# A change to a kernel

A Trainium2 kernel in raw Bass. Each change is traced through the code before it is run; then its result is given, and at the end why.

## The inputs

The reference program's inputs, by name, type and shape:

~~~text
x: float32 [384, 1024]
src: int32 [12288]
dst: int32 [12288]
edge_type_5: int32 [12288]
L0_gnn_edge_type_weights: float32 [4]
L0_gnn_wq: float32 [1024, 1024]
L0_gnn_bq: float32 [1024]
L0_gnn_wk: float32 [1024, 1024]
L0_gnn_bk: float32 [1024]
L0_gnn_wv: float32 [1024, 1024]
L0_gnn_bv: float32 [1024]
L0_gnn_wiq: float32 [1024, 1024]
L0_gnn_biq: float32 [1024]
L0_gnn_wik: float32 [1024, 1024]
L0_gnn_bik: float32 [1024]
L0_gnn_wiv: float32 [1024, 1024]
L0_gnn_biv: float32 [1024]
L0_gnn_wo: float32 [1024, 1024]
L0_gnn_bo: float32 [1024]
L0_mix_wq: float32 [1024, 1024]
L0_mix_wk: float32 [1024, 1024]
L0_mix_wv: float32 [1024, 1024]
L0_mix_wo: float32 [1024, 1024]
L0_mix_bo: float32 [1024]
L0_ffn_expert_sel: float32 [32, 1024]
L0_ffn_keys: float32 [32, 1024, 512]
L0_ffn_values: float32 [32, 512, 1024]
~~~

## The kernel

This version passes the check below. Parts that the changes do not touch are left out, as marked.

~~~python
from contextlib import ExitStack
import concourse.bass as bass
from concourse import mybir
F32 = mybir.dt.float32
FR = mybir.dt.float32r
BF16 = mybir.dt.bfloat16
F16 = mybir.dt.float16
I32 = mybir.dt.int32
U32 = mybir.dt.uint32
ACT = mybir.ActivationFunctionType
ALU = mybir.AluOpType
AX_X = mybir.AxisListType.X
P = 128
N = 384
NT = N // P
D = 1024
DC = D // P
H = 16
HD = D // H
E = 12288
EC = E // P
LAYERS = EC // 2
NE = 32
ES = 512
EF = ES // P
TOPK = 4
HALF = 512
SLOTS_MAX = (N * TOPK) // P + NE - 1
SLOTS = SLOTS_MAX + 3
FAR = 4096.0
NEG = -1.0e30
EPS_LN = 1e-5
EPS_MIX = 1e-6
RAW = 4
SUB = 4
LEAD = 3
PROJ = [("mq", "F"), ("mk", "T"), ("mv", "T"), ("v", "F"), ("mo", "T"), ("q", "F"), ("v2", "T"),
        ("q2", "F"), ("k", "F"), ("k2", "F"), ("o", "T")]
CHUNKS = 4 * len(PROJ)
SUBS = 2 * CHUNKS
CONSTS = ["ident", "after", "ones", "pair", "iota", "iotah", "layer", "own"]
# ... lines 42 to 47 left out
    jobs, bank, signalled, sub, at = {}, 0, 0, 0, 0
# ... lines 49 to 66 left out
def gps_layer_kernel(nc, x, src, dst, typ, etw, W, cols, rows, selT, keys, values, C, xt_dram, y_dram, out):
# ... lines 68 to 70 left out
    with ctx:
        def sb(name, shape, dt):
            return ctx.enter_context(nc.sbuf_tensor(name, shape, dt))
        def sem(name):
            return ctx.enter_context(nc.semaphore(name))
        arena0 = (nc.sbuf_base + 31) // 32 * 32
        arena = sb("arena", [P, 3 * 6144 + 3 * 3072], F32)
        def at(name, shape, dt, off):
            return nc.alloc_sbuf_tensor_at(name, shape, dt, offset=arena0 + off)
        KB = 1024
        A0, A1, A2, F0, F1, F2 = 0, 24 * KB, 48 * KB, 72 * KB, 84 * KB, 96 * KB
# ... lines 82 to 102 left out
        xgTh, xgTl = at("xgTh", [P, DC, P], FR, A0), at("xgTl", [P, DC, P], FR, A0 + 4 * KB)
        hTh, hTl = at("hTh", [P, EF, P], FR, A0 + 8 * KB), at("hTl", [P, EF, P], FR, A0 + 10 * KB)
        xg = at("xg", [P, D], F32, A0 + 12 * KB)
        ysb = at("ysb", [P, D], F32, A0 + 16 * KB)
        hsb = at("hsb", [P, ES], F32, A0 + 20 * KB)
        yk = at("yk", [P, TOPK, D], F32, A1)
        xt = at("xt", [P, NT, D], F32, F0)
        xtT = at("xtT", [P, DC, N], F32, F1)
        route = A2
# ... lines 112 to 121 left out
        small = at("small", [P, 8, NE], F32, route + 15360)
        pos = at("pos", [P, 4, NT * TOPK], F32, route + 16384)
        tabf = at("tabf", [P, 3, SLOTS], F32, route + 17408)
        gidx, pidx = at("gidx", [P, SLOTS], I32, route + 18 * KB), at("pidx", [P, SLOTS], I32, route + 18 * KB + 256)
        acc = sb("acc", [P, NT, D], F32)
        raw = sb("raw", [P, RAW, 4, HALF], F32)
        wh = sb("wh", [P, SUB, 2, HALF], FR)
        wl = sb("wl", [P, SUB, 2, HALF], FR)
        mask = sb("mask", [P, NT, N], F32)
        etmp = sb("etmp", [P, 2, HALF], F32)
        biv_b = sb("biv_b", [P, D], F32)
        cst = {n: sb("c_" + n, list(C[n].shape), C[n].dtype) for n in CONSTS}
        ident, after, ones = cst["ident"], cst["after"], cst["ones"]
# ... lines 135 to 146 left out
        gcol, pcol = sb("gcol", [P, 1], I32), sb("pcol", [P, 1], I32)
        slotx = sb("slotx", [P, SLOTS], I32)
        slots = sb("slots", [P, 1], I32)
        ps = [ctx.enter_context(nc.psum_tensor(f"ps{b}", [P, 512], F32)) for b in range(8)]
        s_x = sem("s_x")
        s_const = sem("s_const")
        s_load = [sem(f"s_load{r}") for r in range(RAW)]
        s_hi = sem("s_hi")
        s_lo = sem("s_lo")
        s_used = sem("s_used")
# ... lines 157 to 162 left out
        s_pch = sem("s_pch")
# ... lines 164 to 174 left out
        s_t = sem("s_t")
# ... lines 176 to 180 left out
        s_xt = sem("s_xt")
        s_xtd = sem("s_xtd")
# ... lines 183 to 186 left out
        s_g = sem("s_g")
        s_xT = sem("s_xT")
# ... lines 189 to 192 left out
        s_hhi = sem("s_hhi")
        s_hlo = sem("s_hlo")
        s_ye0, s_ye1 = sem("s_ye0"), sem("s_ye1")
        s_sc = sem("s_sc")
        s_scd = sem("s_scd")
        s_end = sem("s_end")
        s_yl = sem("s_yl")
        s_fin = sem("s_fin")
# ... lines 201 to 205 left out
        MEMBERS_READY = DC + 2 + 2 * NT + 1 + NT * TOPK + 1
        POS_READY = MEMBERS_READY + 1 + NT + 3 + NT + NT * TOPK + 5
# ... lines 208 to 232 left out
        def link_q(dve, ins, count):
            ins.then_inc(s_dq, 1)
            dve.wait_ge(s_dq, count)
        def edge_mask(link):
            link(nc.vector.copy_predicated(vcode[:, :, :], cellw[:, :, :].bitcast(U32), cellw[:, :, :]))
            link(nc.vector.tensor_single_scalar(cellw[:, :, :].bitcast(I32), vcode[:, :, :].bitcast(I32), 23, ALU.logical_shift_right))
            link(nc.vector.tensor_single_scalar(cellw[:, :, :].bitcast(I32), cellw[:, :, :].bitcast(I32), 3, ALU.bitwise_and))
            link(nc.vector.tensor_copy(mask[:, :, :], cellw[:, :, :].bitcast(I32)))
            link(nc.vector.tensor_scalar(cellw[:, :, :], mask[:, :, :], 0.0, w4[:, 4, 0:1], ALU.is_equal, ALU.mult))
            for k in range(1, 4):
                link(nc.vector.tensor_scalar(mt[:, :, :], mask[:, :, :], float(k), w4[:, 4, k:k + 1], ALU.is_equal, ALU.mult))
                link(nc.vector.tensor_tensor(cellw[:, :, :], cellw[:, :, :], mt[:, :, :], ALU.add))
            link(nc.vector.memset(mask[:, :, :], NEG))
            for t in range(NT):
                link(nc.vector.tensor_scalar(mt[:, t, :], cst["iota"][:, :], cst["own"][:, 2 * NT * TOPK + t:2 * NT * TOPK + t + 1],
                                             None, ALU.is_equal))
            link(nc.vector.tensor_copy(mti[:, :, :], mt[:, :, :]))
            link(nc.vector.tensor_scalar(mt[:, :, :], mt[:, :, :], 0.0, w4[:, 4, 3:4], ALU.mult, ALU.add))
            link(nc.vector.copy_predicated(mask[:, :, :], mti[:, :, :], mt[:, :, :]))
            link(nc.vector.copy_predicated(mask[:, :, :], vcode[:, :, :].bitcast(U32), cellw[:, :, :]))
# ... lines 253 to 318 left out
        def load_done(c):
            return 16 * (c // RAW + 1)
        @block.sync
        def _(sp):
            for t in range(NT):
                sp.dma_start(acc[:, t, :], x[t * P:(t + 1) * P, :]).then_inc(s_x, 16)
            for c in range(CHUNKS):
                if c >= RAW:
                    sp.wait_ge(s_lo, 2 * (c - RAW + 1))
                n = PROJ[c // 4][0]
                sp.dma_start(raw[:, c % RAW, :, :], W[n][c % 4]).then_inc(s_load[c % RAW], 16)
            def expert_chunk(src_ap, e, half, r, free):
                sp.wait_ge(s_lo, free)
                sp.dma_start(raw[:, r, :, :], src_ap[bass.ds(e, 1), half].rearrange("a p k n -> p (a k) n"))\
                    .then_inc(s_load[r], 16)
            sp.wait_ge(s_tab, 1)
            n_slots = sp.value_load(slots[0:1, 0:1], min_val=1, max_val=SLOTS_MAX)
            e0 = sp.value_load(slotx[0:1, 0:1], min_val=0, max_val=NE - 1)
            for half in range(2):
                c = CHUNKS + half
                expert_chunk(keys, e0, half, c % RAW, 2 * (c - RAW + 1))
            with sp.Fori(0, n_slots) as i:
                e1 = sp.value_load(slotx[0:1, bass.ds(i + 1, 1)], min_val=0, max_val=NE - 1)
                for half in range(2):
                    c = CHUNKS + 2 + half
                    expert_chunk(keys, e1, half, c % RAW, 2 * (c - RAW + 1) + 8 * i)
                ei_ = sp.value_load(slotx[0:1, bass.ds(i, 1)], min_val=0, max_val=NE - 1)
                for half in range(2):
                    c = CHUNKS + 4 + half
                    expert_chunk(values, ei_, half, c % RAW, 2 * (c - RAW + 1) + 8 * i)
            e2 = sp.value_load(slotx[0:1, bass.ds(n_slots + 1, 1)], min_val=0, max_val=NE - 1)
            for half in range(2):
                c = CHUNKS + 2 + half
                expert_chunk(keys, e2, half, c % RAW, 2 * (c - RAW + 1) + 8 * n_slots)
            sp.wait_ge(s_end, 1)
            for t in range(NT):
                if t:
                    sp.wait_ge(s_fin, t)
                sp.dma_start(yk[:, :, :], y_dram.rearrange("(k t p) d -> t p k d", k=TOPK, t=NT)[t]).then_inc(s_yl, 16)
            for t in range(NT):
                sp.wait_ge(s_fin, t + 1)
                sp.dma_start(out[t * P:(t + 1) * P, :], acc[:, t, :]).then_inc(s_out, 16)
            sp.wait_ge(s_out, 16 * NT)
        @block.gpsimd
        def _(pool):
            pool.wait_ge(s_const, 16 * n_const)
            pool.wait_ge(s_xn, NT)
            for t in range(NT):
                nc.gpsimd.tensor_tensor(acc[:, t, :], acc[:, t, :], bo_b[:, :], ALU.add).then_inc(s_pch, 1)
                pool.wait_ge(s_pch, t + 1)
            for t in range(NT):
                nc.gpsimd.tensor_tensor(acc[:, t, :], acc[:, t, :], mbo_b[:, :], ALU.add).then_inc(s_bias, 1)
            def pool_wait(s, value):
                pool.wait_ge(s, value)
                pool.sem_inc(s_seen, 1)
            def gather(s, count):
                nc.gpsimd.tensor_copy(gcol[:, :], gidx[:, bass.ds(s, 1)]).then_inc(s_pch, 1)
                pool_wait(s_pch, count)
                nc.gpsimd.indirect_dma_start(xg[:, :], None, xt_dram, bass.IndirectOffsetOnAxis(gcol[:, :].bitcast(U32), 0),
                                             bounds_check=N - 1, oob_is_err=False).then_inc(s_g, 16)
            pool.wait_ge(s_xtd, 16 * NT)
            nc.gpsimd.memset(xg[:, :], 0.0).then_inc(s_pch, 1)
            pool.wait_ge(s_tab, 1)
            n_slots = pool.value_load(slots[0:1, 0:1], min_val=1, max_val=SLOTS_MAX)
            pool.sem_inc(s_scd, 1)
            gather(0, NT + 2)
            pool.wait_ge(s_xT, 1)
            gather(1, NT + 3)
            with pool.Fori(0, n_slots) as i:
                pool_wait(s_xT, i + 2)
                gather(i + 2, 2 * i + NT + 4)
                nc.gpsimd.tensor_copy(pcol[:, :], pidx[:, bass.ds(i, 1)]).then_inc(s_pch, 1)
                pool_wait(s_pch, 2 * i + NT + 5)
                pool_wait(s_ye1, i + 2)
                nc.gpsimd.indirect_dma_start(y_dram, bass.IndirectOffsetOnAxis(pcol[:, :].bitcast(U32), 0), ysb[:, :], None,
                                             bounds_check=TOPK * N - 1, oob_is_err=False).then_inc(s_sc, 16)
                pool.wait_ge(s_sc, 16 * i + 16)
                pool.sem_inc(s_scd, 1)
                pool_wait(s_g, 16 * i + 48)
            pool.sem_inc(s_end, 1)
        @block.scalar
        def _(act):
# ... lines 401 to 414 left out
            def link(ins):
                chain[0] += 1
                ins.then_inc(s_ach, 1)
                act.wait_ge(s_ach, chain[0])
# ... lines 419 to 427 left out
            def bank_of(j, b):
                return ps[4 * j["set"] + b]
# ... lines 430 to 470 left out
            for t in range(NT):
                act.wait_ge(s_xt, t + 1)
                act.dma_start(xt_dram[t * P:(t + 1) * P, :], xt[:, t, :]).then_inc(s_xtd, 16)
            act.wait_ge(s_r, 1)
            nc.scalar.activation(gates[:, :, :], ps[0][:, 0:NT * NE].rearrange("p (t e) -> p t e", e=NE), ACT.Exp,
                                 scale=-1.0).then_inc(s_ra, 1)
            def split_expert(k, i):
                s = SUBS + k
                c = s // 2
                act.wait_ge(s_load[c % RAW], load_done(c) + 16 * i)
                act.wait_ge(s_used, s - SUB + 1 + 8 * i)
                nc.scalar.activation(wh[:, s % SUB], raw[:, c % RAW, 2 * (s % 2):2 * (s % 2) + 2, :], ACT.Copy)\
                    .then_inc(s_hi, 1)
            def x_hi(count):
                act.wait_ge(s_xT, count)
                for b in range(2):
                    ins = nc.scalar.activation(xgTh[:, 4 * b:4 * b + 4, :], ps[2 + b][:, :].rearrange("p (c t) -> p c t", t=P), ACT.Copy)
                ins.then_inc(s_xhi, 1)
            def h_out(used, s):
                act.wait_ge(s_used, used)
                nc.scalar.activation(hsb[:, :], ps[0][:, :], ACT.Relu, scale=tabf[:, 2, bass.ds(s, 1)]).then_inc(s_h, 1)
            def h_hi(count):
                act.wait_ge(s_hT, count)
                nc.scalar.activation(hTh[:, :, :], ps[1][:, :].rearrange("p (c t) -> p c t", t=P), ACT.Copy).then_inc(s_hhi, 1)
            act.wait_ge(s_tab, 1)
            n_slots = act.value_load(slots[0:1, 0:1], min_val=1, max_val=SLOTS_MAX)
            for k in range(3):
                split_expert(k, 0)
            x_hi(1)
            for k in range(3, 4 + LEAD):
                split_expert(k, 0)
            act.wait_ge(s_used, SUBS + 4)
            x_hi(2)
            h_out(SUBS + 4, 0)
            h_hi(1)
            with act.Fori(0, n_slots) as i:
                for k in range(4 + LEAD, 4 + LEAD + 2):
                    split_expert(k, i)
                h_out(SUBS + 8 + 8 * i, i + 1)
                split_expert(4 + LEAD + 2, i)
                x_hi(i + 3)
                for k in range(4 + LEAD + 3, 4 + LEAD + 6):
                    split_expert(k, i)
                act.wait_ge(s_used, SUBS + 12 + 8 * i)
                h_hi(i + 2)
                for k in range(4 + LEAD + 6, 4 + LEAD + 8):
                    split_expert(k, i)
        @block.vector
        def _(dve):
            chain = [0]
            def link(ins):
                chain[0] += 1
                ins.then_inc(s_dch, 1)
                dve.wait_ge(s_dch, chain[0])
            done = [0]
            def split(upto):
                for s in range(done[0], min(upto, SUBS)):
                    dve.wait_ge(s_hi, s + 1)
                    nc.vector.tensor_tensor(wl[:, s % SUB], raw[:, (s // 2) % RAW, 2 * (s % 2):2 * (s % 2) + 2, :],
                                            wh[:, s % SUB].bitcast(F32), ALU.subtract).then_inc(s_lo, 1)
                done[0] = max(done[0], min(upto, SUBS))
            def norms(out_tile, done_sem):
                for t in range(NT):
                    for k in range(2):
                        link(nc.vector.bn_stats(stats[:, t, k, :], acc[:, t, k * 512:(k + 1) * 512]))
                    link(nc.vector.bn_aggr(mv2[:, t, 0:2], stats[:, t, :, :].rearrange("p a b -> p (a b)")))
                v, y, z = mv2[:, :, 1], mv2[:, :, 2], mv2[:, :, 3]
                link(nc.vector.tensor_scalar(v, v, EPS_LN, None, ALU.add))
                link(nc.vector.tensor_single_scalar(z.bitcast(I32), v.bitcast(I32), 1, ALU.logical_shift_right))
                link(nc.vector.tensor_scalar(y.bitcast(I32), z.bitcast(I32), -1.0, float(0x5F3759DF), ALU.mult, ALU.add))
                for _ in range(3):
                    link(nc.vector.tensor_tensor(z, y, y, ALU.mult))
                    link(nc.vector.tensor_tensor(z, z, v, ALU.mult))
                    link(nc.vector.tensor_scalar(z, z, -0.5, 1.5, ALU.mult, ALU.add))
                    link(nc.vector.tensor_tensor(y, y, z, ALU.mult))
                for t in range(NT):
                    nc.vector.tensor_scalar(out_tile[:, t, :], acc[:, t, :], mv2[:, t, 0:1], mv2[:, t, 2:3],
                                            ALU.subtract, ALU.mult).then_inc(done_sem, 1)
# ... lines 549 to 566 left out
            for name in order:
# ... lines 568 to 666 left out
                if name == "o1":
                    dve.wait_ge(s_free, j["first"] + j["banks"] + att_units)
            norms(xt, s_xt)
            for b in range(8):
                dve.wait_ge(s_t, H * NT + b + 1)
                nc.vector.tensor_copy(xtT[:, b, :], ps[b][:, 0:N]).then_inc(s_rv, 1)
            rv = [8]
            def rlink(ins):
                rv[0] += 1
                ins.then_inc(s_rv, 1)
                dve.wait_ge(s_rv, rv[0])
# ... lines 678 to 694 left out
            rlink(nc.vector.tensor_scalar(small[:, 1, :], tot, 0.5, None, ALU.is_gt))
# ... lines 696 to 727 left out
            rlink(nc.vector.tensor_copy(slots[:, :], small[:, 3, NE - 1:NE]))
            dve.wait_ge(s_r, 2 + NT * TOPK)
            tab = ps[2][:, 0:3 * SLOTS].rearrange("p (m s) -> p m s", s=SLOTS)
            rlink(nc.vector.tensor_scalar(gidx[:, :], tab[:, 0, :], -1.0, FAR, ALU.mult, ALU.add))
            rlink(nc.vector.tensor_scalar(pidx[:, :], tab[:, 1, :], -1.0, FAR, ALU.mult, ALU.add))
            nc.vector.tensor_copy(tabf[:, 2, :], tab[:, 2, :]).then_inc(s_tab, 1)
            def split_expert(k, i):
                s = SUBS + k
                dve.wait_ge(s_hi, s + 1 + 8 * i)
                nc.vector.tensor_tensor(wl[:, s % SUB], raw[:, (s // 2) % RAW, 2 * (s % 2):2 * (s % 2) + 2, :],
                                        wh[:, s % SUB].bitcast(F32), ALU.subtract).then_inc(s_lo, 1)
            def x_lo(count):
                dve.wait_ge(s_xhi, count)
                for b in range(2):
                    ins = nc.vector.tensor_tensor(xgTl[:, 4 * b:4 * b + 4, :], ps[2 + b][:, :].rearrange("p (c t) -> p c t", t=P),
                                                  xgTh[:, 4 * b:4 * b + 4, :].bitcast(F32), ALU.subtract)
                ins.then_inc(s_xlo, 1)
            def h_lo(count):
                dve.wait_ge(s_hhi, count)
                nc.vector.tensor_tensor(hTl[:, :, :], ps[1][:, :].rearrange("p (c t) -> p c t", t=P),
                                        hTh[:, :, :].bitcast(F32), ALU.subtract).then_inc(s_hlo, 1)
            dve.wait_ge(s_tab, 1)
            n_slots = dve.value_load(slots[0:1, 0:1], min_val=1, max_val=SLOTS_MAX)
            dve.sem_inc(s_ye0, 1)
            dve.sem_inc(s_ye1, 1)
            for k in range(3):
                split_expert(k, 0)
            x_lo(1)
            for k in range(3, 4 + LEAD):
                split_expert(k, 0)
            x_lo(2)
            h_lo(1)
            with dve.Fori(0, n_slots) as i:
                for k in range(4 + LEAD, 4 + LEAD + 3):
                    split_expert(k, i)
                x_lo(i + 3)
                for k in range(4 + LEAD + 3, 4 + LEAD + 5):
                    split_expert(k, i)
                dve.wait_ge(s_used, SUBS + 10 + 8 * i)
                dve.wait_ge(s_scd, i + 1)
                nc.vector.tensor_copy(ysb[:, 0:HALF], ps[4][:, :]).then_inc(s_ye0, 1)
                split_expert(4 + LEAD + 5, i)
                dve.wait_ge(s_ye0, i + 2)
                h_lo(i + 2)
                nc.vector.tensor_copy(ysb[:, HALF:D], ps[5][:, :]).then_inc(s_ye1, 1)
                for k in range(4 + LEAD + 6, 4 + LEAD + 8):
                    split_expert(k, i)
            for t in range(NT):
                dve.wait_ge(s_yl, 16 * (t + 1))
                for k in range(TOPK):
                    ins = nc.vector.tensor_tensor(acc[:, t, :], acc[:, t, :], yk[:, k, :], ALU.add)
# ... lines 779 to 782 left out
        def _(pe):
            def mm3(o, ah, al, bh_, bl_, start, stop):
                nc.tensor.matmul(o, ah, bh_, start=start, stop=False)
                nc.tensor.matmul(o, ah, bl_, start=False, stop=False)
                return nc.tensor.matmul(o, al, bh_, start=False, stop=stop)
# ... lines 788 to 891 left out
            for q in range(NT * TOPK):
                pe.wait_ge(s_rv, POS_READY + 4 * (q + 1))
                nc.tensor.matmul(ps[2][:, 0:3 * SLOTS], lane1h[:, q % 2, :], slot1h[:, q % 2, :, :].rearrange("p m s -> p (m s)"),
                                 start=(q == 0), stop=(q == NT * TOPK - 1)).then_inc(s_r, 1)
            def half_chunk(k, i, lhs, o, first, fin):
                s = SUBS + k
                pe.wait_ge(s_lo, s + 1 + 8 * i)
                for kb in range(2):
                    b = 2 * lhs[2] + kb
                    last = mm3(o, lhs[0][:, b, :], lhs[1][:, b, :], wh[:, s % SUB, kb, :], wl[:, s % SUB, kb, :],
                               first and kb == 0, fin and kb == 1)
                last.then_inc(s_used, 1)
            def do_keys(k0, i, count):
                pe.wait_ge(s_xlo, count)
                for q in range(4):
                    half_chunk(k0 + q, i, (xgTh, xgTl, q), ps[0][:, :], q == 0, q == 3)
            def do_values(k0, i, count, v):
                pe.wait_ge((s_ye0, s_ye1)[v], count)
                for q in range(2):
                    half_chunk(k0 + q, i, (hTh, hTl, q), ps[4 + v][:, :], q == 0, q == 1)
            def x_T(count):
                pe.wait_ge(s_g, 16 * count)
                for b in range(DC):
                    last = nc.tensor.transpose(ps[2 + b // 4][:, (b % 4) * P:(b % 4 + 1) * P], xg[:, b * P:(b + 1) * P], ident[:, :])
                last.then_inc(s_xT, 1)
            def h_T(count):
                pe.wait_ge(s_h, count)
                for b in range(EF):
                    last = nc.tensor.transpose(ps[1][:, b * P:(b + 1) * P], hsb[:, b * P:(b + 1) * P], ident[:, :])
                last.then_inc(s_hT, 1)
            pe.wait_ge(s_tab, 1)
            n_slots = pe.value_load(slots[0:1, 0:1], min_val=1, max_val=SLOTS_MAX)
            x_T(1)
            do_keys(0, 0, 1)
            x_T(2)
            h_T(1)
            pe.wait_ge(s_hlo, 1)
            with pe.Fori(0, n_slots) as i:
                do_keys(4, i, i + 2)
                x_T(i + 3)
                pe.wait_ge(s_hlo, i + 1)
                do_values(8, i, i + 1, 0)
                h_T(i + 2)
                do_values(10, i, i + 1, 1)
def kernel(**inputs):
    import numpy as _np
    import concourse.bacc as _bacc
    from concourse import mybir as _mybir
    from concourse.bass_utils import run_bass_kernel_spmd as _run
    nc = _bacc.Bacc("TRN2", target_bir_lowering=False, num_devices=1)
    arrays = {}
    def given(name, a):
        a = _np.ascontiguousarray(a)
        arrays["in_" + name] = a
        return nc.dram_tensor("in_" + name, a.shape, _mybir.dt.from_np(a.dtype), kind="ExternalInput").ap()
    a = {k: _np.asarray(v) for k, v in inputs.items()}
    def edge_layout(v):
        return v.reshape(EC, P).T
    def weight_layout(w):
        return w.T.reshape(2, 4, P, 2, HALF).transpose(3, 0, 2, 1, 4).reshape(4, P, 4, HALF)
    gnn, mix, ffn = "L0_gnn_", "L0_mix_", "L0_ffn_"
    names = {"mq": mix + "wq", "mk": mix + "wk", "mv": mix + "wv", "mo": mix + "wo", "q": gnn + "wq", "k": gnn + "wk",
             "v": gnn + "wv", "q2": gnn + "wiq", "k2": gnn + "wik", "v2": gnn + "wiv", "o": gnn + "wo"}
    W = {n: given("w_" + n, weight_layout(a[names[n]])) for n, _ in PROJ}
    cols = {n: given("col_" + n, a[gnn + n].reshape(DC, P).T) for n in ("bq", "bk", "bv", "biq", "bik")}
    rows = {n: given("row_" + n, a[k].reshape(1, D)) for n, k in (("bo", gnn + "bo"), ("mbo", mix + "bo"), ("biv", gnn + "biv"))}
    selT = given("sel", a[ffn + "expert_sel"].reshape(NE, DC, P).transpose(2, 1, 0))
    keys = given("keys", a[ffn + "keys"].reshape(NE, 2, 4, P, ES).transpose(0, 1, 3, 2, 4))
    values = given("values", a[ffn + "values"].reshape(NE, EF, P, 2, HALF).transpose(0, 3, 2, 1, 4))
    f4 = _np.float32
    p = _np.arange(P)
    tok = _np.arange(NT)[None, :, None] * P + p[:, None, None] + _np.zeros((1, 1, TOPK))
    row = tok + _np.arange(TOPK)[None, None, :] * N
    own = _np.concatenate([(FAR - tok).reshape(P, -1), (FAR - row).reshape(P, -1), tok[:, :, 0]], axis=1)
    consts = {
        "ident": _np.eye(P), "after": p[None, :] > p[:, None], "ones": _np.ones((P, P)),
        "pair": (p[None, :] // HD) == (p[:, None] // HD), "iota": _np.tile(_np.arange(N), (P, 1)),
        "layer": _np.tile(4 * (_np.arange(EC) % LAYERS) + 32, (P, 1)), "own": own,
    }
    C = {n: given("c_" + n, v.astype(f4)) for n, v in consts.items() if n != "iotah"}
    C["iotah"] = given("c_iotah", consts["iota"].astype(_np.float16))
    xt_dram = nc.dram_tensor("xt_dram", (N, D), F32).ap()
    y_dram = nc.dram_tensor("y_dram", (TOPK * N, D), F32).ap()
    out = nc.dram_tensor("out_dram", (N, D), F32, kind="ExternalOutput").ap()
    gps_layer_kernel(nc, given("x", a["x"]), given("src", edge_layout(a["src"])), given("dst", edge_layout(a["dst"])),
                     given("typ", edge_layout(a["edge_type_5"])), given("etw", a[gnn + "edge_type_weights"].reshape(1, 4)),
                     W, cols, rows, selT, keys, values, C, xt_dram, y_dram, out)
    r = _run(nc, [arrays], core_ids=[0])
    return r.results[0]["out_dram"]
~~~

## The check

Each version is built for the chip and then run in the instruction-level simulator with its race detector on. The run must end, and the outputs must be finite and agree with the reference within bounds. A version can fail by a data race, a semaphore race, a deadlock, NaN or inf, wrong values, a read of memory that it has not written, or a refusal by the build. The simulator fills memory that was never written with NaN and refuses most reads of bytes that still belong to an earlier tile. The race detector takes semaphore waits and drains, with what follows from them, as order. Queue order serves between TensorE's matmuls and transposes, except in the row-tile case below; on another engine it does not order a compute instruction's write after an earlier compute instruction's read, whatever the distance. It also counts as data races, when nothing orders them, two engines on one PSUM bank and 32-partition quadrant, reads included; two matmuls from different row tiles of one tiling mode into one bank and quadrant; and two Pool instructions in which different Q7 cores both read or both write the same 16 partitions, the cores being counted from each operand's start partition. A wait on an engine's compute instruction covers its earlier compute instructions. Most reads of SBUF or PSUM bytes last written under another tensor's name are refused, padding included.

## Change 1, to the kernel above

~~~diff
--- before.py
+++ after.py
@@ -26,13 +26,17 @@
 TOPK = 4
 HALF = 512
 SLOTS_MAX = (N * TOPK) // P + NE - 1
-SLOTS = SLOTS_MAX + 3
+PAIRS_MIN, PAIRS_MAX = NE // 2, (SLOTS_MAX + 1) // 2
+SLOTS = 2 * PAIRS_MAX + 1
 FAR = 4096.0
 NEG = -1.0e30
 EPS_LN = 1e-5
 EPS_MIX = 1e-6
 RAW = 4
 SUB = 4
+XRAW = 8
+XSUB = 8
+XLEAD = 4
 LEAD = 3
 PROJ = [("mq", "F"), ("mk", "T"), ("mv", "T"), ("v", "F"), ("mo", "T"), ("q", "F"), ("v2", "T"),
         ("q2", "F"), ("k", "F"), ("k2", "F"), ("o", "T")]
@@ -100,12 +104,17 @@
         pT = at("pT", [P, 2, NT, N], F32, A0)
         sm = at("sm", [P, 3, N], F32, A0 + 10 * KB)
         pr = at("pr", [P, 3, N], F32, A0 + 15 * KB)
-        xgTh, xgTl = at("xgTh", [P, DC, P], FR, A0), at("xgTl", [P, DC, P], FR, A0 + 4 * KB)
-        hTh, hTl = at("hTh", [P, EF, P], FR, A0 + 8 * KB), at("hTl", [P, EF, P], FR, A0 + 10 * KB)
-        xg = at("xg", [P, D], F32, A0 + 12 * KB)
-        ysb = at("ysb", [P, D], F32, A0 + 16 * KB)
-        hsb = at("hsb", [P, ES], F32, A0 + 20 * KB)
-        yk = at("yk", [P, TOPK, D], F32, A1)
+        raw_x = [at(f"raw_x{r}", [P, 4, HALF], F32, A1 + 8 * KB * r) for r in range(3)] + [at("raw_x3", [P, 4, HALF], F32, F2)]
+        sub_x = [A0 + 8 * KB * r for r in range(3)] + [F1]
+        wh_x = [at(f"wh_x{r}", [P, 2, HALF], FR, o) for r, o in enumerate(sub_x)]
+        wl_x = [at(f"wl_x{r}", [P, 2, HALF], FR, o + 4 * KB) for r, o in enumerate(sub_x)]
+        xgTh = [at(f"xgTh{p}", [P, DC, P], FR, A2 + 8 * KB * p) for p in range(2)]
+        xgTl = [at(f"xgTl{p}", [P, DC, P], FR, A2 + 8 * KB * p + 4 * KB) for p in range(2)]
+        hTh = [at(f"hTh{p}", [P, EF, P], FR, A2 + 16 * KB + 4 * KB * p) for p in range(2)]
+        hTl = [at(f"hTl{p}", [P, EF, P], FR, A2 + 18 * KB + 4 * KB * p) for p in range(2)]
+        xg = [at(f"xg{p}", [P, D], F32, F0 + 4 * KB * p) for p in range(2)]
+        hsb = at("hsb", [P, ES], F32, F0 + 8 * KB)
+        yk = [at(f"yk{t}", [P, TOPK, D], F32, A0 + 16 * KB * t) for t in range(NT)]
         xt = at("xt", [P, NT, D], F32, F0)
         xtT = at("xtT", [P, DC, N], F32, F1)
         route = A2
@@ -121,8 +130,8 @@
         i8f = at("i8f", [P, NT, 8], F32, route + 14592)
         small = at("small", [P, 8, NE], F32, route + 15360)
         pos = at("pos", [P, 4, NT * TOPK], F32, route + 16384)
-        tabf = at("tabf", [P, 3, SLOTS], F32, route + 17408)
-        gidx, pidx = at("gidx", [P, SLOTS], I32, route + 18 * KB), at("pidx", [P, SLOTS], I32, route + 18 * KB + 256)
+        tabf = at("tabf", [P, 3, SLOTS], F32, F2 + 8 * KB)
+        gidx, pidx = at("gidx", [P, SLOTS], I32, F2 + 9 * KB), at("pidx", [P, SLOTS], I32, F2 + 9 * KB + 512)
         acc = sb("acc", [P, NT, D], F32)
         raw = sb("raw", [P, RAW, 4, HALF], F32)
         wh = sb("wh", [P, SUB, 2, HALF], FR)
@@ -130,6 +139,7 @@
         mask = sb("mask", [P, NT, N], F32)
         etmp = sb("etmp", [P, 2, HALF], F32)
         biv_b = sb("biv_b", [P, D], F32)
+        ysb = [at("ysb0", [P, D], F32, F1 + 8 * KB), etmp[:, :, :].rearrange("p a b -> p (a b)")]
         cst = {n: sb("c_" + n, list(C[n].shape), C[n].dtype) for n in CONSTS}
         ident, after, ones = cst["ident"], cst["after"], cst["ones"]
         col = sb("col", [P, len(cols), DC], F32)
@@ -144,13 +154,14 @@
         mv2 = sb("mv2", [P, NT, 4], F32)
         kss = sb("kss", [P, DC], F32)
         mx = sb("mx", [P, 4, H * NT], F32)
-        gcol, pcol = sb("gcol", [P, 1], I32), sb("pcol", [P, 1], I32)
+        gcol = [sb(f"gcol{p}", [P, 1], I32) for p in range(2)]
+        pcol = sb("pcol", [P, 1], I32)
         slotx = sb("slotx", [P, SLOTS], I32)
         slots = sb("slots", [P, 1], I32)
         ps = [ctx.enter_context(nc.psum_tensor(f"ps{b}", [P, 512], F32)) for b in range(8)]
         s_x = sem("s_x")
         s_const = sem("s_const")
-        s_load = [sem(f"s_load{r}") for r in range(RAW)]
+        s_load = [sem(f"s_load{r}") for r in range(XRAW)]
         s_hi = sem("s_hi")
         s_lo = sem("s_lo")
         s_used = sem("s_used")
@@ -184,7 +195,7 @@
         s_rv = sem("s_rv")
         s_ra = sem("s_ra")
         s_tab = sem("s_tab")
-        s_g = sem("s_g")
+        s_g = [sem("s_g0"), sem("s_g1")]
         s_xT = sem("s_xT")
         s_xhi = sem("s_xhi")
         s_xlo = sem("s_xlo")
@@ -196,7 +207,7 @@
         s_sc = sem("s_sc")
         s_scd = sem("s_scd")
         s_end = sem("s_end")
-        s_yl = sem("s_yl")
+        s_yl = [sem(f"s_yl{t}") for t in range(NT)]
         s_fin = sem("s_fin")
         s_out = sem("s_out")
         s_rv_a = sem("s_rv_a")
@@ -318,6 +329,12 @@
                 eng.wait_ge(s_bank, j["signals"] + b + 1)
         def load_done(c):
             return 16 * (c // RAW + 1)
+        raw_of = [raw[:, r, :, :] for r in range(RAW)] + [t[:, :, :] for t in raw_x]
+        wh_of = [wh[:, r, :, :] for r in range(SUB)] + [t[:, :, :] for t in wh_x]
+        wl_of = [wl[:, r, :, :] for r in range(SUB)] + [t[:, :, :] for t in wl_x]
+        def x_load_done(c, j):
+            r = c % XRAW
+            return 16 * ((CHUNKS // RAW if r < RAW else 0) + c // XRAW + 1) + 16 * j
         @block.sync
         def _(sp):
             for t in range(NT):
@@ -327,34 +344,30 @@
                     sp.wait_ge(s_lo, 2 * (c - RAW + 1))
                 n = PROJ[c // 4][0]
                 sp.dma_start(raw[:, c % RAW, :, :], W[n][c % 4]).then_inc(s_load[c % RAW], 16)
-            def expert_chunk(src_ap, e, half, r, free):
-                sp.wait_ge(s_lo, free)
-                sp.dma_start(raw[:, r, :, :], src_ap[bass.ds(e, 1), half].rearrange("a p k n -> p (a k) n"))\
-                    .then_inc(s_load[r], 16)
+            def expert_half(src_ap, e, half, c):
+                sp.dma_start(raw_of[c % XRAW], src_ap[bass.ds(e, 1), half].rearrange("a p k n -> p (a k) n"))\
+                    .then_inc(s_load[c % XRAW], 16)
+            def expert_chunks(src_ap, e, c, j):
+                for half in range(2):
+                    sp.wait_ge(s_lo, SUBS + 2 * (c + half - XRAW + 1) + 16 * j)
+                    expert_half(src_ap, e, half, c + half)
+            for half in range(2):
+                sp.wait_ge(s_lo, 2 * (CHUNKS + half - RAW + 1))
+                sp.dma_start(raw_of[half], keys[0, half]).then_inc(s_load[half], 16)
             sp.wait_ge(s_tab, 1)
-            n_slots = sp.value_load(slots[0:1, 0:1], min_val=1, max_val=SLOTS_MAX)
-            e0 = sp.value_load(slotx[0:1, 0:1], min_val=0, max_val=NE - 1)
-            for half in range(2):
-                c = CHUNKS + half
-                expert_chunk(keys, e0, half, c % RAW, 2 * (c - RAW + 1))
-            with sp.Fori(0, n_slots) as i:
-                e1 = sp.value_load(slotx[0:1, bass.ds(i + 1, 1)], min_val=0, max_val=NE - 1)
-                for half in range(2):
-                    c = CHUNKS + 2 + half
-                    expert_chunk(keys, e1, half, c % RAW, 2 * (c - RAW + 1) + 8 * i)
-                ei_ = sp.value_load(slotx[0:1, bass.ds(i, 1)], min_val=0, max_val=NE - 1)
-                for half in range(2):
-                    c = CHUNKS + 4 + half
-                    expert_chunk(values, ei_, half, c % RAW, 2 * (c - RAW + 1) + 8 * i)
-            e2 = sp.value_load(slotx[0:1, bass.ds(n_slots + 1, 1)], min_val=0, max_val=NE - 1)
-            for half in range(2):
-                c = CHUNKS + 2 + half
-                expert_chunk(keys, e2, half, c % RAW, 2 * (c - RAW + 1) + 8 * n_slots)
+            last = sp.value_load(slots[0:1, 0:1], min_val=PAIRS_MIN - 1, max_val=PAIRS_MAX - 1)
+            with sp.Fori(0, last) as j:
+                e = [sp.value_load(slotx[0:1, bass.ds(2 * j + q, 1)], min_val=0, max_val=NE - 1) for q in range(3)]
+                for p in range(2):
+                    expert_chunks(keys, e[p + 1], 2 + 4 * p, j)
+                    expert_chunks(values, e[p], 4 + 4 * p, j)
+            e = [sp.value_load(slotx[0:1, bass.ds(2 * last + q, 1)], min_val=0, max_val=NE - 1) for q in range(2)]
+            expert_chunks(keys, e[1], 2, last)
+            expert_chunks(values, e[0], 4, last)
+            expert_chunks(values, e[1], 6, last)
             sp.wait_ge(s_end, 1)
             for t in range(NT):
-                if t:
-                    sp.wait_ge(s_fin, t)
-                sp.dma_start(yk[:, :, :], y_dram.rearrange("(k t p) d -> t p k d", k=TOPK, t=NT)[t]).then_inc(s_yl, 16)
+                sp.dma_start(yk[t][:, :, :], y_dram.rearrange("(k t p) d -> t p k d", k=TOPK, t=NT)[t]).then_inc(s_yl[t], 16)
             for t in range(NT):
                 sp.wait_ge(s_fin, t + 1)
                 sp.dma_start(out[t * P:(t + 1) * P, :], acc[:, t, :]).then_inc(s_out, 16)
@@ -371,30 +384,41 @@
             def pool_wait(s, value):
                 pool.wait_ge(s, value)
                 pool.sem_inc(s_seen, 1)
-            def gather(s, count):
-                nc.gpsimd.tensor_copy(gcol[:, :], gidx[:, bass.ds(s, 1)]).then_inc(s_pch, 1)
+            def gather(s, p, count):
+                nc.gpsimd.tensor_copy(gcol[p][:, :], gidx[:, bass.ds(s, 1)]).then_inc(s_pch, 1)
                 pool_wait(s_pch, count)
-                nc.gpsimd.indirect_dma_start(xg[:, :], None, xt_dram, bass.IndirectOffsetOnAxis(gcol[:, :].bitcast(U32), 0),
-                                             bounds_check=N - 1, oob_is_err=False).then_inc(s_g, 16)
+                nc.gpsimd.indirect_dma_start(xg[p][:, :], None, xt_dram, bass.IndirectOffsetOnAxis(gcol[p][:, :].bitcast(U32), 0),
+                                             bounds_check=N - 1, oob_is_err=False).then_inc(s_g[p], 16)
+            def pool_slot(j, p, count, ahead):
+                s = 2 * j + p
+                if ahead:
+                    pool_wait(s_xT, s + 2)
+                    gather(s + 3, 1 - p, count + 1)
+                nc.gpsimd.tensor_copy(pcol[:, :], pidx[:, bass.ds(s, 1)]).then_inc(s_pch, 1)
+                pool_wait(s_pch, count + (2 if ahead else 1))
+                pool_wait(s_ye0, s + 3)
+                pool_wait(s_ye1, s + 3)
+                nc.gpsimd.indirect_dma_start(y_dram, bass.IndirectOffsetOnAxis(pcol[:, :].bitcast(U32), 0), ysb[p][:, :], None,
+                                             bounds_check=TOPK * N - 1, oob_is_err=False).then_inc(s_sc, 16)
+                pool_wait(s_sc, 16 * s + 16)
+                pool.sem_inc(s_scd, 1)
             pool.wait_ge(s_xtd, 16 * NT)
-            nc.gpsimd.memset(xg[:, :], 0.0).then_inc(s_pch, 1)
+            pool.wait_ge(s_t, H * NT + 8)
+            for p in range(2):
+                nc.gpsimd.memset(xg[p][:, :], 0.0).then_inc(s_pch, 1)
             pool.wait_ge(s_tab, 1)
-            n_slots = pool.value_load(slots[0:1, 0:1], min_val=1, max_val=SLOTS_MAX)
-            pool.sem_inc(s_scd, 1)
-            gather(0, NT + 2)
+            last = pool.value_load(slots[0:1, 0:1], min_val=PAIRS_MIN - 1, max_val=PAIRS_MAX - 1)
+            pool.sem_inc(s_scd, 2)
+            gather(0, 0, NT + 3)
+            gather(1, 1, NT + 4)
             pool.wait_ge(s_xT, 1)
-            gather(1, NT + 3)
-            with pool.Fori(0, n_slots) as i:
-                pool_wait(s_xT, i + 2)
-                gather(i + 2, 2 * i + NT + 4)
-                nc.gpsimd.tensor_copy(pcol[:, :], pidx[:, bass.ds(i, 1)]).then_inc(s_pch, 1)
-                pool_wait(s_pch, 2 * i + NT + 5)
-                pool_wait(s_ye1, i + 2)
-                nc.gpsimd.indirect_dma_start(y_dram, bass.IndirectOffsetOnAxis(pcol[:, :].bitcast(U32), 0), ysb[:, :], None,
-                                             bounds_check=TOPK * N - 1, oob_is_err=False).then_inc(s_sc, 16)
-                pool.wait_ge(s_sc, 16 * i + 16)
-                pool.sem_inc(s_scd, 1)
-                pool_wait(s_g, 16 * i + 48)
+            gather(2, 0, NT + 5)
+            with pool.Fori(0, last) as j:
+                for p in range(2):
+                    pool_slot(j, p, 4 * j + 2 * p + NT + 5, True)
+            for p in range(2):
+                pool_slot(last, p, 4 * last + p + NT + 5, False)
+            pool_wait(s_g[0], 16 * last + 32)
             pool.sem_inc(s_end, 1)
         @block.scalar
         def _(act):
@@ -471,50 +495,65 @@
             for t in range(NT):
                 act.wait_ge(s_xt, t + 1)
                 act.dma_start(xt_dram[t * P:(t + 1) * P, :], xt[:, t, :]).then_inc(s_xtd, 16)
+            def split_expert(k, j):
+                c = k // 2
+                act.wait_ge(s_load[c % XRAW], x_load_done(c, j))
+                if k >= XSUB or k < SUB:
+                    act.wait_ge(s_used, SUBS + k + 1 - (XSUB if k >= XSUB else SUB) + 16 * j)
+                nc.scalar.activation(wh_of[k % XSUB], raw_of[c % XRAW][:, 2 * (k % 2):2 * (k % 2) + 2, :], ACT.Copy)\
+                    .then_inc(s_hi, 1)
+            for k in range(XLEAD):
+                split_expert(k, 0)
             act.wait_ge(s_r, 1)
             nc.scalar.activation(gates[:, :, :], ps[0][:, 0:NT * NE].rearrange("p (t e) -> p t e", e=NE), ACT.Exp,
                                  scale=-1.0).then_inc(s_ra, 1)
-            def split_expert(k, i):
-                s = SUBS + k
-                c = s // 2
-                act.wait_ge(s_load[c % RAW], load_done(c) + 16 * i)
-                act.wait_ge(s_used, s - SUB + 1 + 8 * i)
-                nc.scalar.activation(wh[:, s % SUB], raw[:, c % RAW, 2 * (s % 2):2 * (s % 2) + 2, :], ACT.Copy)\
-                    .then_inc(s_hi, 1)
-            def x_hi(count):
+            def x_hi(count, p):
                 act.wait_ge(s_xT, count)
                 for b in range(2):
-                    ins = nc.scalar.activation(xgTh[:, 4 * b:4 * b + 4, :], ps[2 + b][:, :].rearrange("p (c t) -> p c t", t=P), ACT.Copy)
+                    ins = nc.scalar.activation(xgTh[p][:, 4 * b:4 * b + 4, :], ps[2 + b][:, :].rearrange("p (c t) -> p c t", t=P), ACT.Copy)
                 ins.then_inc(s_xhi, 1)
             def h_out(used, s):
                 act.wait_ge(s_used, used)
                 nc.scalar.activation(hsb[:, :], ps[0][:, :], ACT.Relu, scale=tabf[:, 2, bass.ds(s, 1)]).then_inc(s_h, 1)
-            def h_hi(count):
+            def h_hi(count, p):
                 act.wait_ge(s_hT, count)
-                nc.scalar.activation(hTh[:, :, :], ps[1][:, :].rearrange("p (c t) -> p c t", t=P), ACT.Copy).then_inc(s_hhi, 1)
+                nc.scalar.activation(hTh[p][:, :, :], ps[1][:, :].rearrange("p (c t) -> p c t", t=P), ACT.Copy).then_inc(s_hhi, 1)
+            def y_second(j, p, used):
+                act.wait_ge(s_used, used)
+                act.wait_ge(s_scd, 2 * j + p + 1)
+                nc.scalar.activation(ysb[p][:, HALF:D], ps[5 + 2 * p][:, :], ACT.Copy).then_inc(s_ye1, 1)
+            def act_slot(j, p, ahead):
+                k = 8 * p
+                used = SUBS + 8 * p + 16 * j
+                for q in range(8, 10):
+                    split_expert(k + q, j)
+                h_out(used + 8, 2 * j + p + 1)
+                split_expert(k + 10, j)
+                if ahead:
+                    x_hi(2 * j + p + 3, p)
+                split_expert(k + 11, j)
+                h_hi(2 * j + p + 2, 1 - p)
+                for q in range(12, 14):
+                    split_expert(k + q, j)
+                y_second(j, p, used + 12)
+                for q in range(14, 16):
+                    split_expert(k + q, j)
             act.wait_ge(s_tab, 1)
-            n_slots = act.value_load(slots[0:1, 0:1], min_val=1, max_val=SLOTS_MAX)
-            for k in range(3):
+            last = act.value_load(slots[0:1, 0:1], min_val=PAIRS_MIN - 1, max_val=PAIRS_MAX - 1)
+            act.sem_inc(s_ye1, 2)
+            x_hi(1, 0)
+            for k in range(4, 6):
                 split_expert(k, 0)
-            x_hi(1)
-            for k in range(3, 4 + LEAD):
+            x_hi(2, 1)
+            for k in range(6, 4 + XLEAD):
                 split_expert(k, 0)
-            act.wait_ge(s_used, SUBS + 4)
-            x_hi(2)
             h_out(SUBS + 4, 0)
-            h_hi(1)
-            with act.Fori(0, n_slots) as i:
-                for k in range(4 + LEAD, 4 + LEAD + 2):
-                    split_expert(k, i)
-                h_out(SUBS + 8 + 8 * i, i + 1)
-                split_expert(4 + LEAD + 2, i)
-                x_hi(i + 3)
-                for k in range(4 + LEAD + 3, 4 + LEAD + 6):
-                    split_expert(k, i)
-                act.wait_ge(s_used, SUBS + 12 + 8 * i)
-                h_hi(i + 2)
-                for k in range(4 + LEAD + 6, 4 + LEAD + 8):
-                    split_expert(k, i)
+            h_hi(1, 0)
+            with act.Fori(0, last) as j:
+                for p in range(2):
+                    act_slot(j, p, True)
+            act_slot(last, 0, False)
+            y_second(last, 1, SUBS + 16 + 16 * last)
         @block.vector
         def _(dve):
             chain = [0]
@@ -666,7 +705,13 @@
                     edge_mask(link)
                 if name == "o1":
                     dve.wait_ge(s_free, j["first"] + j["banks"] + att_units)
+            def split_expert(k, j):
+                dve.wait_ge(s_hi, SUBS + k + 1 + 16 * j)
+                nc.vector.tensor_tensor(wl_of[k % XSUB], raw_of[(k // 2) % XRAW][:, 2 * (k % 2):2 * (k % 2) + 2, :],
+                                        wh_of[k % XSUB].bitcast(F32), ALU.subtract).then_inc(s_lo, 1)
             norms(xt, s_xt)
+            for k in range(XLEAD):
+                split_expert(k, 0)
             for b in range(8):
                 dve.wait_ge(s_t, H * NT + b + 1)
                 nc.vector.tensor_copy(xtT[:, b, :], ps[b][:, 0:N]).then_inc(s_rv, 1)
@@ -692,7 +737,7 @@
             dve.wait_ge(s_r, 2)
             rlink(nc.vector.tensor_copy(rank[:, :, :], ps[1][:, 0:(NT + 1) * NE].rearrange("p (t e) -> p t e", e=NE)))
             tot = rank[:, NT, :]
-            rlink(nc.vector.tensor_scalar(small[:, 1, :], tot, 0.5, None, ALU.is_gt))
+            rlink(nc.vector.memset(small[:, 1, :], 1.0))
             for t in range(1, NT):
                 rlink(nc.vector.scalar_tensor_tensor(small[:, 1, :], tot, t * P + 0.5, small[:, 1, :], ALU.is_gt, ALU.add))
             rlink(nc.vector.memset(small[:, 2, :], 0.0))
@@ -725,57 +770,57 @@
                                           iota[:, 0:SLOTS, None].to_broadcast([P, SLOTS, NE]), ALU.is_le))
             rlink(nc.vector.tensor_reduce(tabf[:, 0, :], cmp[:, :, :], AX_X, ALU.add))
             rlink(nc.vector.tensor_scalar(slotx[:, :], tabf[:, 0, :], float(NE - 1), None, ALU.min))
-            rlink(nc.vector.tensor_copy(slots[:, :], small[:, 3, NE - 1:NE]))
+            rlink(nc.vector.tensor_scalar(slots[:, :], small[:, 3, NE - 1:NE], -1.0, None, ALU.add))
+            rlink(nc.vector.tensor_single_scalar(slots[:, :], slots[:, :], 1, ALU.logical_shift_right))
             dve.wait_ge(s_r, 2 + NT * TOPK)
             tab = ps[2][:, 0:3 * SLOTS].rearrange("p (m s) -> p m s", s=SLOTS)
             rlink(nc.vector.tensor_scalar(gidx[:, :], tab[:, 0, :], -1.0, FAR, ALU.mult, ALU.add))
             rlink(nc.vector.tensor_scalar(pidx[:, :], tab[:, 1, :], -1.0, FAR, ALU.mult, ALU.add))
             nc.vector.tensor_copy(tabf[:, 2, :], tab[:, 2, :]).then_inc(s_tab, 1)
-            def split_expert(k, i):
-                s = SUBS + k
-                dve.wait_ge(s_hi, s + 1 + 8 * i)
-                nc.vector.tensor_tensor(wl[:, s % SUB], raw[:, (s // 2) % RAW, 2 * (s % 2):2 * (s % 2) + 2, :],
-                                        wh[:, s % SUB].bitcast(F32), ALU.subtract).then_inc(s_lo, 1)
-            def x_lo(count):
+            def x_lo(count, p):
                 dve.wait_ge(s_xhi, count)
                 for b in range(2):
-                    ins = nc.vector.tensor_tensor(xgTl[:, 4 * b:4 * b + 4, :], ps[2 + b][:, :].rearrange("p (c t) -> p c t", t=P),
-                                                  xgTh[:, 4 * b:4 * b + 4, :].bitcast(F32), ALU.subtract)
+                    ins = nc.vector.tensor_tensor(xgTl[p][:, 4 * b:4 * b + 4, :], ps[2 + b][:, :].rearrange("p (c t) -> p c t", t=P),
+                                                  xgTh[p][:, 4 * b:4 * b + 4, :].bitcast(F32), ALU.subtract)
                 ins.then_inc(s_xlo, 1)
-            def h_lo(count):
+            def h_lo(count, p):
                 dve.wait_ge(s_hhi, count)
-                nc.vector.tensor_tensor(hTl[:, :, :], ps[1][:, :].rearrange("p (c t) -> p c t", t=P),
-                                        hTh[:, :, :].bitcast(F32), ALU.subtract).then_inc(s_hlo, 1)
+                nc.vector.tensor_tensor(hTl[p][:, :, :], ps[1][:, :].rearrange("p (c t) -> p c t", t=P),
+                                        hTh[p][:, :, :].bitcast(F32), ALU.subtract).then_inc(s_hlo, 1)
+            def y_first(j, p, used):
+                dve.wait_ge(s_used, used)
+                dve.wait_ge(s_scd, 2 * j + p + 1)
+                nc.vector.tensor_copy(ysb[p][:, 0:HALF], ps[4 + 2 * p][:, :]).then_inc(s_ye0, 1)
+            def dve_slot(j, p, ahead):
+                k = 8 * p
+                for q in range(8, 11):
+                    split_expert(k + q, j)
+                if ahead:
+                    x_lo(2 * j + p + 3, p)
+                split_expert(k + 11, j)
+                y_first(j, p, SUBS + 10 + 8 * p + 16 * j)
+                h_lo(2 * j + p + 2, 1 - p)
+                for q in range(12, 16):
+                    split_expert(k + q, j)
             dve.wait_ge(s_tab, 1)
-            n_slots = dve.value_load(slots[0:1, 0:1], min_val=1, max_val=SLOTS_MAX)
-            dve.sem_inc(s_ye0, 1)
-            dve.sem_inc(s_ye1, 1)
-            for k in range(3):
+            last = dve.value_load(slots[0:1, 0:1], min_val=PAIRS_MIN - 1, max_val=PAIRS_MAX - 1)
+            dve.sem_inc(s_ye0, 2)
+            x_lo(1, 0)
+            for k in range(4, 6):
                 split_expert(k, 0)
-            x_lo(1)
-            for k in range(3, 4 + LEAD):
+            x_lo(2, 1)
+            for k in range(6, 4 + XLEAD):
                 split_expert(k, 0)
-            x_lo(2)
-            h_lo(1)
-            with dve.Fori(0, n_slots) as i:
-                for k in range(4 + LEAD, 4 + LEAD + 3):
-                    split_expert(k, i)
-                x_lo(i + 3)
-                for k in range(4 + LEAD + 3, 4 + LEAD + 5):
-                    split_expert(k, i)
-                dve.wait_ge(s_used, SUBS + 10 + 8 * i)
-                dve.wait_ge(s_scd, i + 1)
-                nc.vector.tensor_copy(ysb[:, 0:HALF], ps[4][:, :]).then_inc(s_ye0, 1)
-                split_expert(4 + LEAD + 5, i)
-                dve.wait_ge(s_ye0, i + 2)
-                h_lo(i + 2)
-                nc.vector.tensor_copy(ysb[:, HALF:D], ps[5][:, :]).then_inc(s_ye1, 1)
-                for k in range(4 + LEAD + 6, 4 + LEAD + 8):
-                    split_expert(k, i)
-            for t in range(NT):
-                dve.wait_ge(s_yl, 16 * (t + 1))
+            h_lo(1, 0)
+            with dve.Fori(0, last) as j:
+                for p in range(2):
+                    dve_slot(j, p, True)
+            dve_slot(last, 0, False)
+            y_first(last, 1, SUBS + 14 + 16 * last)
+            for t in range(NT):
+                dve.wait_ge(s_yl[t], 16)
                 for k in range(TOPK):
-                    ins = nc.vector.tensor_tensor(acc[:, t, :], acc[:, t, :], yk[:, k, :], ALU.add)
+                    ins = nc.vector.tensor_tensor(acc[:, t, :], acc[:, t, :], yk[t][:, k, :], ALU.add)
                     if k < TOPK - 1:
                         link(ins)
                 ins.then_inc(s_fin, 1)
@@ -893,46 +938,52 @@
                 pe.wait_ge(s_rv, POS_READY + 4 * (q + 1))
                 nc.tensor.matmul(ps[2][:, 0:3 * SLOTS], lane1h[:, q % 2, :], slot1h[:, q % 2, :, :].rearrange("p m s -> p (m s)"),
                                  start=(q == 0), stop=(q == NT * TOPK - 1)).then_inc(s_r, 1)
-            def half_chunk(k, i, lhs, o, first, fin):
-                s = SUBS + k
-                pe.wait_ge(s_lo, s + 1 + 8 * i)
+            def half_chunk(k, j, lhs, q, o, first, fin):
+                pe.wait_ge(s_lo, SUBS + k + 1 + 16 * j)
                 for kb in range(2):
-                    b = 2 * lhs[2] + kb
-                    last = mm3(o, lhs[0][:, b, :], lhs[1][:, b, :], wh[:, s % SUB, kb, :], wl[:, s % SUB, kb, :],
+                    b = 2 * q + kb
+                    last = mm3(o, lhs[0][:, b, :], lhs[1][:, b, :], wh_of[k % XSUB][:, kb, :], wl_of[k % XSUB][:, kb, :],
                                first and kb == 0, fin and kb == 1)
                 last.then_inc(s_used, 1)
-            def do_keys(k0, i, count):
+            def do_keys(k, j, p, count):
                 pe.wait_ge(s_xlo, count)
                 for q in range(4):
-                    half_chunk(k0 + q, i, (xgTh, xgTl, q), ps[0][:, :], q == 0, q == 3)
-            def do_values(k0, i, count, v):
-                pe.wait_ge((s_ye0, s_ye1)[v], count)
+                    half_chunk(k + q, j, (xgTh[p], xgTl[p]), q, ps[0][:, :], q == 0, q == 3)
+            def do_values(k, j, p, v):
+                if v == 0:
+                    pe.wait_ge(s_hlo, 2 * j + p + 1)
+                pe.wait_ge((s_ye0, s_ye1)[v], 2 * j + p + 1)
                 for q in range(2):
-                    half_chunk(k0 + q, i, (hTh, hTl, q), ps[4 + v][:, :], q == 0, q == 1)
-            def x_T(count):
-                pe.wait_ge(s_g, 16 * count)
+                    half_chunk(k + q, j, (hTh[p], hTl[p]), q, ps[4 + 2 * p + v][:, :], q == 0, q == 1)
+            def x_T(p, landed):
+                pe.wait_ge(s_g[p], landed)
                 for b in range(DC):
-                    last = nc.tensor.transpose(ps[2 + b // 4][:, (b % 4) * P:(b % 4 + 1) * P], xg[:, b * P:(b + 1) * P], ident[:, :])
+                    last = nc.tensor.transpose(ps[2 + b // 4][:, (b % 4) * P:(b % 4 + 1) * P], xg[p][:, b * P:(b + 1) * P], ident[:, :])
                 last.then_inc(s_xT, 1)
             def h_T(count):
                 pe.wait_ge(s_h, count)
                 for b in range(EF):
                     last = nc.tensor.transpose(ps[1][:, b * P:(b + 1) * P], hsb[:, b * P:(b + 1) * P], ident[:, :])
                 last.then_inc(s_hT, 1)
+            def pe_slot(j, p, ahead):
+                do_keys(4 + 8 * p, j, 1 - p, 2 * j + p + 2)
+                if ahead:
+                    x_T(p, 16 * j + 32)
+                do_values(8 + 8 * p, j, p, 0)
+                h_T(2 * j + p + 2)
+                do_values(10 + 8 * p, j, p, 1)
             pe.wait_ge(s_tab, 1)
-            n_slots = pe.value_load(slots[0:1, 0:1], min_val=1, max_val=SLOTS_MAX)
-            x_T(1)
-            do_keys(0, 0, 1)
-            x_T(2)
+            last_round = pe.value_load(slots[0:1, 0:1], min_val=PAIRS_MIN - 1, max_val=PAIRS_MAX - 1)
+            x_T(0, 16)
+            do_keys(0, 0, 0, 1)
+            x_T(1, 16)
             h_T(1)
-            pe.wait_ge(s_hlo, 1)
-            with pe.Fori(0, n_slots) as i:
-                do_keys(4, i, i + 2)
-                x_T(i + 3)
-                pe.wait_ge(s_hlo, i + 1)
-                do_values(8, i, i + 1, 0)
-                h_T(i + 2)
-                do_values(10, i, i + 1, 1)
+            with pe.Fori(0, last_round) as j:
+                for p in range(2):
+                    pe_slot(j, p, True)
+            pe_slot(last_round, 0, False)
+            do_values(12, last_round, 1, 0)
+            do_values(14, last_round, 1, 1)
 def kernel(**inputs):
     import numpy as _np
     import concourse.bacc as _bacc
~~~

### Trace

1. Hunks in order.
 - Constants: `PAIRS_MIN`=16, `PAIRS_MAX`=22, `SLOTS` 46 → 45, `XRAW`=`XSUB`=8, `XLEAD`=4.
 - Arena: raw_x at 24..48K and 96..104K; wh_x/wl_x at 0..24K and 84..92K; xgTh/xgTl at 48..64K; hTh/hTl at 64..72K; xg at 72..80K; hsb at 80..82K; yk at 0..48K.
 - tabf, gidx and pidx move to 104..106K; ysb becomes 92..96K plus `etmp`.
 - Two `gcol`; eight `s_load`; two `s_g`; three `s_yl`.
 - SP: early load of expert 0, then pair loops. Pool, ACT, DVE and PE: pair loops with a tail; value banks ps[4..7].
 - Routing: one slot minimum per expert; `slots` becomes (n-1)>>1.

2. Slot count. `memset(small[:, 1, :], 1.0)` gives every expert one slot, plus one above 128 members and one above 256. The minimum is 32. Twelve extras need at least 6·257=1542 or 12·129=1548 members, above 1536, so the maximum is 43. (n-1)>>1 lies in 15..21, matching `min_val`/`max_val`. Slot 0 is always expert 0, so the early `keys[0, half]` is the right weight.

3. Do indices leave 45 columns? With last=21, j ends at 20: gather(s+3) reaches 44, h_out reaches 42 and then 43 in the tail, slotx reaches 43. All fit. A builder bounding j by 21 inclusively would see 46 for the gather; nothing printed shows such a rule, so this remains a small risk. Unused columns decode to 4096 and are skipped by bounds_check; their scale is 0, and xg was memset, so the values are finite.

4. The extra rlink. The shift adds one s_rv step directly before `dve.wait_ge(s_r, 2 + NT * TOPK)`. PE's last wait is POS_READY+48, met before that point, since DVE could not otherwise pass the s_r wait in the passing version. The memset replaces one rlink by one rlink. The shift runs on I32, as in `norms`.

5. Weight loads. The early chunks wait for s_lo 82 and 84, the ends of chunks 40 and 41. Chunk c=2 waits for only 88-10=78, while raw[2]'s old holder needs 86. Is this a race? `sp.wait_ge(s_tab, 1)` stands before it, and that increment is DVE's, after s_lo=92; a wait on a compute instruction covers that engine's earlier compute instructions. It is ordered. c=8, j=0 waits for 90: subs 0,1 are done. c=2, j=1 waits for 94: subs 4,5 are done. c=4, j=1 waits for 98: subs 8,9.

6. Load counts. r<4 has 11 earlier loads, so c=0 needs 16·12 and c=8 needs 16·13; r≥4 starts at 16. Each ring place gets one load per j, and each is issued after the former was consumed, so no two in flight share a semaphore. The tail issues c=2..7, with c=6,7 holding the values of e[1]. ACT splits 0..7, then 16 per j, then 8..15; PE consumes 0..3, 4..19 per j, then 4..15. Totals agree at 16(last+1).

7. Split rings. k≥8 waits for s_used SUBS+k-7+16j, which is the user of place k-8. k<4 waits for SUBS+k-3, the old four-place ring. k=4..7 are written after ACT's s_tab. wl follows s_hi, hence s_used transitively. The early splits of ACT and DVE depend only on SP loads whose waits are already met, so they block nothing.

8. Overlays. wh_x3 and ysb0 overlie xtT, last read by PE's router before s_tab. xg overlies xt: Pool waits for s_xtd 48 and the newly added `s_t, H * NT + 8`. hsb also overlies xt[:,2], and ACT itself never waits for its own DMA reads. However, h_out waits for s_used, PE waited for s_g, and Pool waited for s_xtd: ordered. xgTh overlies route, finished at s_tab; gidx, pidx and tabf have left A2. What F2 held during attention is in lines left out; norms follows the last projection, and no printed line uses F2's earlier tenants afterwards.

9. Pool counts. Bias 3, memsets 5, gathers 6, 7, 8 = NT+5. j=0,p=0: gather 9, pcol 10; p=1: 11, 12; j=1 starts at NT+9. The tail gives 4last+NT+6, then +7. All match. The removed s_g wait guarded xg/gcol reuse: now gather(s+3) waits for s_xT≥s+2, so slot s+1, same parity, was gathered and transposed. pcol is rewritten after the s_sc wait. xg0 receives last+2 gathers, and the closing wait is 16last+32.

10. PSUM. ps[0]: the next keys come after h_T, which waits for h_out. ps[2],[3]: do_keys waits for s_xlo s+2 before x_T(slot s+2). ps[1]: s_hlo s+1 precedes the next h_T. ps[4+2p]: PE waits for s_ye0≥s+1; starting from 2, this means slot s-2 was evacuated. ACT's copy of ps[5+2p] waits for SUBS+12+8p+16j, DVE's for +10. ACT and DVE use different banks. In the tail, ps[6] is read at +14 and ps[7] at +16.

11. SBUF doubles. hTh[1-p] is rewritten after h_T(slot s+1), which follows PE's values of slot s-1. hsb is rewritten after keys of slot s+1, which follow h_T(slot s). ysb[p]: s_scd≥s+1, starting from 2, proves the scatter of slot s-2. Pool waits for both s_ye0 and s_ye1 at s+3, replacing DVE's removed self-wait.

12. Can it hang? j=0: PE keys 4..7 are presplit; ACT splits 8,9, h_out, 10, x_hi(3). Gather 2 was already issued after s_xT 1. DVE splits 8,9,10, x_lo(3), 11, then waits for PE's 8,9, which need only those. PE's h_T needs h_out; its 10,11 need split 11, done before y_first. ACT's y_second needs 11 only, and splits 12,13 need s_used +5,+6. Last trip and tail: s_xlo 2last+2 and s_hlo 2last+2 are both reached. No cycle.

13. End. s_end follows both final ye waits and s_sc, so arena readers are finished before yk at 0..48K. Each yk has its own semaphore and tile.

14. Semaphore steps. The +2 starts come from the queue that later increments the same semaphore (s_ye1 moves to ACT whole), and the later increments of s_ye0 and s_ye1 follow PE or Pool waits on them, those of s_scd DVE and ACT waits on it. The new ACT write is fp32 PSUM to SBUF, legal; Pool touches SBUF only.

15. Weighing. No fault was followed to a failure. The riskiest new access is the ring write with the loose s_lo bound at c=2, closed by `sp.wait_ge(s_tab, 1)`; next is hsb over xt, closed through s_g and s_xtd. Residual risk lies in F2's unseen tenants and index bounds in the builder. The forecast is that it will pass.

Verdict before the run: it passes the check (chance of passing: 80 in 100).

### Result

The version passed the check.

## Why change 1 passed

A near version failed with a data race:

~~~text
RaceCondition: Single-core race (core 0)
WRITE(xg0_93) without proper synchronization with prior op READ(xt_99) which is PE instruction #2585, but this WRITE is only synchronized with PE instructions through #2584.
Prior Instruction I-6696 :  PE Matmult wait:S[s_xt]>=3 out=[dt.float32@ps0_set:[[512, 128], [1, 128]]] in=[dt.float32@c_ident_set:[[128, 128], [1, 128]], dt.float32@xt_99_set:[[3072, 128], [1, 128]]] start_tensor_calc=True stop_tensor_calc=True is_transpose=True tile_size=(128, 128) tile_position=(0, 0) 
Current Instruction I-431 :  PL Memset wait:S[s_xtd]>=48 out=[dt.float32@xg0_93_set:[[1024, 128], [1, 1024]]] mode=Const constant=0  update:S[s_pch]++1
~~~

From that version to this one:

~~~diff
--- before.py
+++ after.py
@@ -404,4 +404,5 @@
                 pool.sem_inc(s_scd, 1)
             pool.wait_ge(s_xtd, 16 * NT)
+            pool.wait_ge(s_t, H * NT + 8)
             for p in range(2):
                 nc.gpsimd.memset(xg[p][:, :], 0.0).then_inc(s_pch, 1)
~~~

The change moves `xg` from `A0 + 12 * KB` onto `F0`, where `xt` lives. `xg[0]` fills 72 to 76 KB, exactly the bytes of `xt[:, 0, :]`.

Pool's memset of `xg[p]` therefore has two sets of earlier readers to outlast. The DMAs into `xt_dram` are covered by `pool.wait_ge(s_xtd, 16 * NT)`. The PE transposes that feed `xtT` are not, because ACT issued those DMAs after waiting for `s_xt`, not for these transposes.

`pool.wait_ge(s_t, H * NT + 8)` covers them. It asks for 56, the same count DVE needs before it copies the last bank, b = 7, into `xtT`. By the check's rule, a wait on an engine's compute instruction covers its earlier compute instructions.

The near version lacks only that line. Its message names the pair: Pool's memset of `xg0_93`, waiting only for `s_xtd` >= 48, against PE #2585, a transpose reading `xt_99`, with Pool ordered after PE only through #2584. The rule comes from the check and the message.

In the kernel before the change, `xg` shared no bytes with `xt`, so `s_xtd` did not have to order the memset after these PE reads.

On a chip. No chip run of this version is shown, and a pass in the simulator leaves that open.

The trace in hindsight. The forecast was right. Step 8 decided it by quoting the added `s_t, H * NT + 8`, but it did not name the PE reads that line covers. Step 15 ranked the c=2 load and `hsb` as riskiest instead.
Step 7, "depend only on SP loads", is false: ACT's k = 0 to 3 also wait for `s_used` 85 to 88.
Step 12, "which need only those", is false: PE's 8, 9 also stand behind `x_T` (`s_g[0]` 32), `s_hlo` 1 and `s_ye0` 1.
Step 12, "needs 11 only", is false: `y_second` also waits for `s_scd` 1. All these counts are reached, so no cycle follows.
The result settles the builder index bound of step 3 and the F2 tenants of step 8. The router and route-area claims in step 8 rested partly on left-out lines.

To carry over. When a buffer is moved onto another tensor's bytes, list every reader of the old tensor on each engine and DMA queue, and find a wait that covers each before the first write; here the wait on the DMA reads did not cover the PE reads.
